# A change to a kernel

A Trainium2 kernel in raw Bass for eight cores. Each change is traced through the code before it is run; then its result is given, and at the end why.

## The inputs

From the reference program:

~~~python
kernel_name = 'mk_seq_postln_d1_jaxref_1024_78b8cc'
def setup_inputs(seed: int = 0):
    np.random.seed(seed)
    _w = jnp.asarray
    def _L0_attn_setup():
        import jax, jax.numpy as jnp
        import numpy as np
        from math import sqrt
        D_MODEL = 1024
        NUM_HEADS = 16
        MASK_VAL = -100000000.0
        def _proj_heads(x, w, h):
            d = w.shape[0] // h
            w = w.reshape(h, d, w.shape[1])
            return jnp.einsum('bsi,hdi->bhsd', x, w)
        key = jax.random.key(seed)
        k1, k2, k3, k4, k5 = jax.random.split(key, 5)
        scale = 1.0 / sqrt(D_MODEL)
        return {'in_features': jax.random.normal(k1, (2, 2048, D_MODEL), dtype=jnp.float32), 'q_proj_weight': jax.random.normal(k2, (D_MODEL, D_MODEL), dtype=jnp.float32) * scale, 'k_proj_weight': jax.random.normal(k3, (D_MODEL, D_MODEL), dtype=jnp.float32) * scale, 'v_proj_weight': jax.random.normal(k4, (D_MODEL, D_MODEL), dtype=jnp.float32) * scale, 'o_proj_weight': jax.random.normal(k5, (D_MODEL, D_MODEL), dtype=jnp.float32) * scale}
    _L0_attn_in = _L0_attn_setup()
    def _L0_ffn_setup():
        import jax, jax.numpy as jnp
        import numpy as np
        DIM = 1024
        def _reference_tuple_inner(x, W_r, W_k, W_v, mu_r, mu_k):
            B, T, C = x.shape
            x_prev = jnp.concatenate([jnp.zeros((B, 1, C), x.dtype), x[:, :-1, :]], axis=1)
            xr = mu_r * x + (1.0 - mu_r) * x_prev
            xk = mu_k * x + (1.0 - mu_k) * x_prev
            r = jax.nn.sigmoid(jnp.einsum('btc,dc->btd', xr, W_r))
            k = jnp.einsum('btc,dc->btd', xk, W_k)
            k_act = jnp.square(jax.nn.relu(k))
            out = r * jnp.einsum('btc,dc->btd', k_act, W_v)
            new_state = x[:, -1, :]
            return (out, new_state)
        key = jax.random.key(seed)
        ks = jax.random.split(key, 6)
        B, T, C = (8, 2048, DIM)
        x = jax.random.normal(ks[0], (B, T, C), dtype=jnp.float32)
        s = 1.0 / np.sqrt(C)
        W_r = jax.random.uniform(ks[1], (C, C), jnp.float32, -s, s)
        W_k = jax.random.uniform(ks[2], (C, C), jnp.float32, -s, s)
        W_v = jax.random.uniform(ks[3], (C, C), jnp.float32, -s, s)
        mu_r = jax.random.uniform(ks[4], (C,), jnp.float32)
        mu_k = jax.random.uniform(ks[5], (C,), jnp.float32)
        return {'x': x, 'W_r': W_r, 'W_k': W_k, 'W_v': W_v, 'mu_r': mu_r, 'mu_k': mu_k}
    _L0_ffn_in = _L0_ffn_setup()
    _d = {
        "L0_attn_in_features": _L0_attn_in["in_features"],
        "L0_attn_q_proj_weight": _L0_attn_in["q_proj_weight"],
        "L0_attn_k_proj_weight": _L0_attn_in["k_proj_weight"],
        "L0_attn_v_proj_weight": _L0_attn_in["v_proj_weight"],
        "L0_attn_o_proj_weight": _L0_attn_in["o_proj_weight"],
        "L0_ffn_W_r": _L0_ffn_in["W_r"],
        "L0_ffn_W_k": _L0_ffn_in["W_k"],
        "L0_ffn_W_v": _L0_ffn_in["W_v"],
        "L0_ffn_mu_r": _L0_ffn_in["mu_r"],
        "L0_ffn_mu_k": _L0_ffn_in["mu_k"],
    }
    _x0 = _d["L0_attn_in_features"]
    _d["L0_attn_in_features"] = jax.random.normal(jax.random.fold_in(jax.random.key(seed), 1), (16, 2048, 1024), dtype=_x0.dtype)
    del _x0
    return _d
~~~

## The kernel

This version passes the check below. Parts that the changes do not touch are left out, as marked.

~~~python
import numpy as np
import ml_dtypes
from contextlib import ExitStack
import concourse.bass as bass
import concourse.mybir as mybir
from concourse.bass_utils import run_bass_kernel_spmd
F32 = mybir.dt.float32
BF16 = mybir.dt.bfloat16
I32 = mybir.dt.int32
AF = mybir.ActivationFunctionType
ALU = mybir.AluOpType
SEQS = 2
T = 2048
D = 1024
NCH = 8
SPW = 512
NSP = T // SPW
G = SEQS * NSP
NPAIR = 8
EXP_BIAS = -12.0
EPS = 1e-5
MAGIC = float(0x5F3759DF)
WNAMES = ["wq", "wk", "wv", "wo", "wr", "wkf", "wvf"]
RING = 4
NP = 6
NR = 3
NU = 3
NB = 3
LAG = 2
XALT = (1,)
DENSE = 1.75
HALF = DENSE / 2
AGE = 4.0
class Ctr:
    def __init__(self, ctx, nc, name):
        self.h = ctx.enter_context(nc.semaphore(name))
        self.v = 0
    def inc(self, instr, by, when):
        instr.then_inc(self.h, by)
        self.v += by
        return (self, self.v, when)
class Lane:
    def __init__(self, eng, ctr):
        self.e = eng
        self.c = ctr
        self.seen = {}
        self.clock = 0.0
    def need(self, *toks):
        for t in toks:
            if t is None:
                continue
            c, v, when = t
            self.clock = max(self.clock, when)
            if self.seen.get(c, 0) < v:
                self.e.wait_ge(c.h, v)
                self.seen[c] = v
    def done(self, instr, us=0.0):
        self.clock += us
        return self.c.inc(instr, 1, self.clock + 0.1)
    def dma(self, ctr, instr, us):
        self.clock += 0.6
        return ctr.inc(instr, 16, self.clock + us)
def build_nc():
    nc = bass.Bass("TRN2", target_bir_lowering=False)
    x_h = nc.dram_tensor("x", [SEQS, T, D], F32, kind="ExternalInput").ap()
    xt_h = nc.dram_tensor("xt", [G, 128, NCH * SPW], F32, kind="ExternalInput").ap()
    w_h = {n: nc.dram_tensor(n, [2, 128, NCH * 512], F32, kind="ExternalInput").ap()
           for n in WNAMES}
    mur_h = nc.dram_tensor("mur", [128, 8], F32, kind="ExternalInput").ap()
    muk_h = nc.dram_tensor("muk", [128, 8], F32, kind="ExternalInput").ap()
    idf_h = nc.dram_tensor("idf", [128, 128], F32, kind="ExternalInput").ap()
    tri_h = nc.dram_tensor("tri", [128, 128], BF16, kind="ExternalInput").ap()
    y_h = nc.dram_tensor("y", [SEQS, T, D], F32, kind="ExternalOutput").ap()
    wscr = nc.dram_tensor("wscr", [14, 128, NCH * 512], BF16, kind="Internal").ap()
    ctx = ExitStack()
    with ctx:
        def sb(name, shape, dt):
            return ctx.enter_context(nc.sbuf_tensor(name, shape, dt))
        def ps(name, cols):
            return ctx.enter_context(nc.psum_tensor(name, [128, cols], F32))
        PE = Lane(nc.tensor, Ctr(ctx, nc, "s_pe"))
        VE = Lane(nc.vector, Ctr(ctx, nc, "s_ve"))
        SE = Lane(nc.scalar, Ctr(ctx, nc, "s_se"))
        GP = Lane(nc.gpsimd, Ctr(ctx, nc, "s_gp"))
        SY = Lane(nc.sync, None)
        ring = [sb(f"ring{i}", [128, NCH * 512], BF16) for i in range(RING)]
        Kt = sb("Kt", [128, NPAIR * T], BF16)
        Vt = sb("Vt", [128, 16 * D], BF16)
        xT_f = sb("xT", [128, NCH * SPW // 2], F32)
        xT_s = xT_f[:].bitcast(BF16)
        QO_f = [sb(f"QO{i}", [128, NPAIR * SPW // 2], F32) for i in range(2)]
        QO = [q[:].bitcast(BF16) for q in QO_f]
        P = sb("P", [128, NP * 1024], BF16)
        kact = sb("kact", [128, NCH * SPW], BF16)
        xT = [kact[:] if g in XALT else xT_s for g in range(G)]
        x1 = [sb(f"x1_{i}", [128, D], F32) for i in range(4)]
        x1c = [sb(f"x1c{i}", [128, SPW + 1], F32) for i in range(2)]
        lastc = sb("lastc", [128, NCH], F32)
        tmp = [sb(f"tmp{i}", [128, SPW], F32) for i in range(2)]
        xr = sb("xr", [128, NCH * SPW], BF16)
        xk = sb("xk", [128, NCH * SPW], BF16)
        krelu = [sb(f"krelu{i}", [128, SPW], F32) for i in range(2)]
        rbuf = [sb(f"rbuf{i}", [128, 512], F32) for i in range(NR)]
        rec = [sb(f"rec{i}", [128, 256], F32) for i in range(NB)]
        rb = [sb(f"rb{i}", [128, 512], F32) for i in range(NB)]
        u_s = [sb(f"u_s{i}", [128, 512], F32) for i in range(NU)]
        idf = sb("idf_s", [128, 128], F32)
        tri = sb("tri_s", [128, 128], BF16)
        ones = sb("ones", [128, 32], BF16)
        murs = sb("murs", [128, 8], F32)
        muks = sb("muks", [128, 8], F32)
        ln = {key: {n: sb(f"{n}_{key}", [128, w], F32) for n, w in
                    [("stats", 48), ("mv", 8), ("v", 4), ("h", 4), ("y", 4), ("t", 4)]} for key in "ab"}
        S = [ps(f"S{i}", 1024) for i in range(2)]
        PVb = ps("PVb", 512)
        DEN = ps("DEN", 512)
        DB = [ps(f"DB{i}", 512) for i in range(2)]
        cst = Ctr(ctx, nc, "cst")
        xts = [Ctr(ctx, nc, f"xts{i}") for i in range(2)]
        xtq = [Ctr(ctx, nc, f"xq{i}") for i in range(4)]
        wlq = [[Ctr(ctx, nc, f"wq{i}_{q}") for q in range(4)] for i in range(RING)]
        wlc = [Ctr(ctx, nc, f"wc{i}") for i in range(RING)]
        wlk = Ctr(ctx, nc, "wk")
        wst = [Ctr(ctx, nc, f"ws{i}") for i in range(RING)]
        xsl = [Ctr(ctx, nc, f"xl{i}") for i in range(4)]
        dgs = [Ctr(ctx, nc, f"dg{i}") for i in range(NB)]
        ysem = [Ctr(ctx, nc, f"ys{i}") for i in range(4)]
        tok = {}
        bg = []
        def later(lane, us, fn, *needs, first=False):
            piece = (lane, us, max([0.0] + [t[2] for t in needs if t]), fn, first)
            at = sum(p[4] for p in bg) if first else len(bg)
            bg.insert(at, piece)
        def have(key):
            while key not in tok:
                bg.pop(0)[3]()
            return tok[key]
        def fill(until):
            i = 0
            while i < len(bg):
                lane, us, at, fn, first = bg[i]
                if first or at < until - AGE:
                    us = 0.0
                if max(lane.clock, at) + us <= until + 0.3:
                    bg.pop(i)
                    fn()
                    i = 0
                else:
                    i += 1
        x1l = Vt[:, 0:2 * 520 * NCH].bitcast(F32)
        tml = Kt[:, 8192:8192 + 2 * SPW * NCH].bitcast(F32)
        banks = [DB[0][:], DB[1][:]]
        bank_free = {}
        dn = [0]
        def next_bank():
            return dn[0] % len(banks)
        def dense_bank():
            b = next_bank()
            dn[0] += 1
            PE.need(bank_free.get(b))
            return b
        HALVES = {"K0": [("wk", 0)], "K1": [("wk", 1)], "Q0": [("wq", 0)], "Q1": [("wq", 1)],
                  "V0": [("wv", 0)], "V1": [("wv", 1)], "O": [("wo", 0), ("wo", 1)],
                  "F": [("wkf", 0), ("wkf", 1)], "T": [], "T+Q1": [("wq", 1)],
                  "RV": [("wr", 0), ("wvf", 0), ("wr", 1), ("wvf", 1)]}
        def stages(g):
            p, n = g - 1, g + 1
            own = [("V1", g)] if g > 1 else []
            after = [("Q0", n), ("K0", n)] if n < G else []
            if n % NSP:
                after.append(("V0", n))
            return own + [("O", p), ("K1", g), ("T+Q1", p), ("F", p), ("RV", p)] + after
        START = ["Q1", "K1", "K0", "Q0", "V0", "V1"]
        order = [(st, 0) for st in START]
        for g in range(1, G):
            order += stages(g)
            if g + 1 < G and (g + 1) % NSP == 0:
                order.append(("V0", g + 1))
        order += [(st, G - 1) for st in ("O", "F", "RV")]
        uses = [w for st, _ in order for w in HALVES[st]]
        wfree = {}
        cast_at = [0.0]
        nxt = [0, 0]
        def wtile(n):
            e = n - (len(uses) - 2)
            return Kt[:, 4096 * e:4096 * e + 4096] if e >= 0 else ring[n % RING][:]
        def load_last():
            for n in (len(uses) - 2, len(uses) - 1):
                GP.need(tok[("pair_s", G - 1, 3)])
                tok[("w", n)] = GP.dma(wlk, GP.e.dma_start(
                    out=wtile(n), in_=wscr[2 * WNAMES.index(uses[n][0]) + uses[n][1]]), 8.0)
        def load_weight():
            n = nxt[0]
            if n >= len(uses) - 2:
                return
            nxt[0] += 1
            w, half = uses[n]
            slot = n % RING
            i = 2 * WNAMES.index(w) + half
            if n < RING:
                for q in range(4):
                    if q == 1 and n == 0:
                        load_xt(0)
                    cast_at[0] = max(cast_at[0], GP.clock) + 2.0
                    c = slice(1024 * q, 1024 * q + 1024)
                    tok[("wq", n, q)] = tok[("w", n)] = GP.dma(wlq[n][q], GP.e.dma_start(
                        out=ring[slot][:, c], in_=w_h[w][half, :, c]), cast_at[0] - GP.clock)
                def keep():
                    SY.need(*[tok[("wq", n, q)] for q in range(4)])
                    tok[("scr", w, half)] = SY.dma(
                        wst[slot], SY.e.dma_start(out=wscr[i], in_=ring[slot][:]), 6.0)
                later(SY, 0.1, keep, tok[("w", n)])
                return
            if n >= RING:
                GP.need(wfree[n - RING], have(("scr",) + uses[n - RING]))
            if uses.index((w, half)) == n:
                cast_at[0] = max(cast_at[0], GP.clock) + 10.0
                t = GP.dma(wlc[slot], GP.e.dma_start(out=ring[slot][:], in_=w_h[w][half]),
                           cast_at[0] - GP.clock)
                def keep():
                    SY.need(t)
                    tok[("scr", w, half)] = SY.dma(
                        wst[slot], SY.e.dma_start(out=wscr[i], in_=ring[slot][:]), 6.0)
                later(SY, 0.1, keep, t)
            else:
                GP.need(have(("scr", w, half)))
                t = GP.dma(wlc[slot], GP.e.dma_start(out=ring[slot][:], in_=wscr[i]), 8.0)
            tok[("w", n)] = t
            if n == len(START) - 1:
                load_xt(1)
        def take_weight():
            n = nxt[1]
            nxt[1] += 1
            return n
        def release_weight(n, t):
            wfree[n] = t
            later(GP, 0.5, load_weight, t)
        def evict(t, dst, src, *frees, relu=False):
            ve = max([VE.clock, t[2]] + [f[2] for f in frees if f]) + 0.74
            se = max([SE.clock, t[2]] + [f[2] for f in frees if f]) + 0.62
            if ve <= se:
                VE.need(t, *frees)
                return VE.done(nc.vector.tensor_scalar(out=dst, in0=src, scalar1=0.0, scalar2=None,
                                                       op0=ALU.max) if relu else
                               nc.vector.tensor_copy(out=dst, in_=src), 0.74)
            SE.need(t, *frees)
            return SE.done(nc.scalar.activation(out=dst, in_=src, func=AF.Relu) if relu else
                           nc.scalar.copy(out=dst, in_=src), 0.62)
        SY.dma(cst, nc.sync.dma_start(out=idf[:], in_=idf_h), 2.0)
        SY.dma(cst, nc.sync.dma_start(out=tri[:], in_=tri_h), 2.0)
        SY.dma(cst, nc.sync.dma_start(out=murs[:], in_=mur_h), 2.0)
        consts = SY.dma(cst, nc.sync.dma_start(out=muks[:], in_=muk_h), 2.0)
        ready = VE.done(nc.vector.memset(ones[:], 1.0))
        def load_xt(g):
            if g == 0:
                for q in range(4):
                    cast_at[0] = max(cast_at[0], GP.clock) + 2.0
                    c = slice(1024 * q, 1024 * q + 1024)
                    tok[("xt", g)] = t = GP.dma(xtq[q], GP.e.dma_start(
                        out=xT[g][:, c], in_=xt_h[g][:, c]), cast_at[0] - GP.clock)
                    tok[("xtq", g, 2 * q)] = tok[("xtq", g, 2 * q + 1)] = t
            elif g < G:
                if g in XALT:
                    GP.need(tok[("vfmm", g - 3)] if g > 3 else None)
                else:
                    GP.need(tok[("xtmm", g - 2 if g - 1 in XALT else g - 1)])
                cast_at[0] = max(cast_at[0], GP.clock) + 10.0
                tok[("xt", g)] = GP.dma(xts[g in XALT], GP.e.dma_start(out=xT[g], in_=xt_h[g]),
                                        cast_at[0] - GP.clock)
        def x_rows(g, u):
            s, c = divmod(g, NSP)
            return s, SPW * c + 128 * u
        def xtile(g, u):
            if g < G - 1:
                return x1[u][:]
            return (xT_f if u < 2 else QO_f[g % 2 ^ 1])[:, D * (u % 2):D * (u % 2) + D]
        def load_x(g, u):
            s, t0 = x_rows(g, u)
            if g < G - 1:
                SY.need(tok[("ystore", g - 1, u)] if g else tok[("xtmm", 0)])
            else:
                SY.need(tok[("xtmm", g)] if u < 2 else tok[("omm", g - 1)])
            tok[("x", g, u)] = SY.dma(xsl[u], SY.e.dma_start(out=xtile(g, u), in_=x_h[s, t0:t0 + 128, :]),
                                      6.0)
        xt_reads = {}
        def xt_read(g, t):
            xt_reads[g] = xt_reads.get(g, 0) + 1
            if xt_reads[g] < 24:
                return
            tok[("xtmm", g)] = t
            nx = g + 2 if g + 1 in XALT else g + 1
            if g not in XALT and nx not in XALT:
                later(GP, 0.6, lambda: load_xt(nx), t)
            if g == G - 1:
                for u in range(2):
                    later(SY, 0.6, lambda u=u: load_x(g, u), t)
        groups = [1]
        def dense_mm(b, lhs, rhs, cch):
            w = 128 // groups[0]
            for r in range(0, 128, w):
                mi = nc.tensor.matmul(out=b[r:r + w], lhsT=lhs[:, r:r + w], rhs=rhs,
                                      start=(cch == 0), stop=(cch == NCH - 1))
            return mi
        def qk_item(which, g, dch, wn, rel=True):
            c = g % NSP
            def run():
                b = dense_bank()
                if wn < RING:
                    PE.need(tok[("wq", wn, dch % 4)])
                else:
                    PE.need(have(("w", wn)))
                for cch in range(NCH):
                    if cch == NCH // 2:
                        PE.clock += HALF
                        yield
                    PE.need(tok.get(("xtq", g, cch), have(("xt", g))))
                    o = 1024 * (dch % 4) + 128 * cch
                    mi = dense_mm(banks[b], wtile(wn)[:, o:o + 128], xT[g][:, SPW * cch:SPW * cch + SPW], cch)
                t = PE.done(mi, HALF)
                xt_read(g, t)
                fill(t[2])
                if which == "Q":
                    old = tok.get(("omm", g - 2))
                    dst = QO[g % 2][:, SPW * dch:SPW * dch + SPW]
                else:
                    old = tok.get(("pair_s", g - 1, dch)) if c == 0 else None
                    dst = Kt[:, T * dch + SPW * c:T * dch + SPW * c + SPW]
                bank_free[b] = tok[(which, g, dch)] = evict(t, dst, banks[b], old)
# ... lines 329 to 331 left out
        def v_item(g, half, u, wn, rel=True):
            i = 4 * (g % NSP) + u
            def run():
                b = dense_bank()
# ... lines 336 to 344 left out
                bank_free[b] = tok[("V", g, half, u)] = evict(
                    t, Vt[:, D * i + 512 * half:D * i + 512 * half + 512], banks[b],
                    tok.get(("attn_mm", g - 1)) if g % NSP == 0 else None)
                xt_read(g, t)
                if u == 3 and rel:
                    release_weight(wn, t)
            return run
        def part(g, u):
            return (0, 1, 2, 3) if g < G - 1 else (0, 1) if u < 2 else (2, 3)
        def ln_rstd(key, g, us):
            c = slice(us[0], us[-1] + 1)
            var = ln[key]["mv"][:].rearrange("p (u k) -> p u k", k=2)[:, c, 1]
            V_ = nc.vector
            lnv, lnh, lny, lnt = [ln[key][n] for n in "vhyt"]
            VE.need(tok[(key, "aggr", g)])
            VE.need(VE.done(V_.tensor_scalar(out=lnv[:, c], in0=var, scalar1=EPS, scalar2=None,
                                             op0=ALU.add), 0.22))
# ... lines 362 to 369 left out
            for _ in range(3):
# ... lines 371 to 376 left out
                VE.need(t)
            tok[(key, "rstd", g, us)] = t
            for u in us:
                later(VE, 0.85, lambda u=u: ln_apply(key, g, u), t, first=g == G - 1)
        halves = {}
        def ln_stats(key, g, u, half, src):
            VE.need(src)
            t = VE.done(nc.vector.bn_stats(out=ln[key]["stats"][:, 12 * u + 6 * half:12 * u + 6 * half + 6],
                                           in_=xtile(g, u)[:, 512 * half:512 * half + 512]), 0.75)
            us = part(g, u)
            seen = halves.setdefault((key, g, us), [])
            seen.append(u)
            if seen.count(u) == 2:
                VE.need(t)
                tok[(key, "aggr", g)] = ta = VE.done(nc.vector.bn_aggr(
                    out=ln[key]["mv"][:, 2 * u:2 * u + 2], in_=ln[key]["stats"][:, 12 * u:12 * u + 12]), 0.25)
                if len(seen) == 2 * len(us):
                    later(VE, 3.0, lambda: ln_rstd(key, g, us), ta, first=g == G - 1)
        def ln_apply(key, g, u):
            VE.need(tok[(key, "rstd", g, part(g, u))])
            tok[(key, "x", g, u)] = t = VE.done(nc.vector.tensor_scalar(
                out=xtile(g, u), in0=xtile(g, u), scalar1=ln[key]["mv"][:, 2 * u:2 * u + 1],
                scalar2=ln[key]["y"][:, u:u + 1], op0=ALU.subtract, op1=ALU.mult), 0.82)
            if key == "b":
                later(SY, 0.6, lambda: store(g, u), t)
        def o_item(g, half, u, wn):
            def run():
# ... lines 404 to 420 left out
                bank_free[b] = tz = VE.done(
                    nc.vector.tensor_tensor(out=xtile(g, u)[:, 512 * half:512 * half + 512],
                                            in0=banks[b], in1=xtile(g, u)[:, 512 * half:512 * half + 512],
                                            op=ALU.add), 0.75)
                later(VE, 0.7, lambda: ln_stats("a", g, u, half, tz), tz)
                if u == 3:
                    release_weight(wn, t)
                    if half == 1:
                        tok[("omm", g)] = t
                        if g == G - 2:
                            for uu in range(2, 4):
                                later(SY, 0.6, lambda uu=uu: load_x(g + 1, uu), t)
            return run
        tn = [0]
        fn = [0]
        def t_item(g, ch, us):
            n = 128 * len(us)
            c0 = SPW * ch + 128 * us[0]
            def run():
                i = tn[0]
                tn[0] += 1
                k = i % 2
                if ch == 0 and us[0] == 0 and g % NSP == 0:
                    GP.need(tok[("mix", i - 1)] if i else None)
                    tok[("lastc", g)] = GP.done(nc.gpsimd.memset(lastc[:], 0.0), 0.1)
                b = dense_bank()
                for u in us:
                    PE.need(have(("a", "x", g, u)))
                    v = 128 * (u - us[0])
                    mi = nc.tensor.transpose(out=banks[b][:, v:v + 128],
                                             in_=xtile(g, u)[:, 128 * ch:128 * ch + 128],
                                             identity=idf[:])
                t = PE.done(mi, 0.11 * len(us))
                fill(t[2])
                bank_free[b] = tc = evict(t, x1c[k][:, 1:n + 1], banks[b][:, 0:n],
                                          have(("mix", i - 2)) if i > 1 else None)
                def change():
                    GP.need(tc, tok.get(("lastc", g)))
                    t0 = GP.done(nc.gpsimd.tensor_copy(out=x1c[k][:, 0:1], in_=lastc[:, ch:ch + 1]), 0.25)
                    GP.need(t0)
                    GP.done(nc.gpsimd.tensor_copy(out=lastc[:, ch:ch + 1],
                                                  in_=x1c[k][:, n:n + 1]), 0.35)
                    tt = GP.done(nc.gpsimd.tensor_tensor(
                        out=tmp[k][:, 0:n], in0=x1c[k][:, 1:n + 1], in1=x1c[k][:, 0:n],
                        op=ALU.subtract), 0.1 + n / 512)
                    later(VE, 0.1 + n / 750, lambda: mixk(tt), tt)
                def mixk(tt):
                    VE.need(tt, tok.get(("fmm", g - 1)))
                    tok[("mixed", g, us, ch)] = VE.done(nc.vector.scalar_tensor_tensor(
                        out=xk[:, c0:c0 + n], in0=tmp[k][:, 0:n], scalar=muks[:, ch:ch + 1],
                        in1=x1c[k][:, 0:n], op0=ALU.mult, op1=ALU.add), 0.1 + n / 750)
                    later(VE, 0.1 + n / 750, mixr)
                def mixr():
                    VE.need(tok.get(("rmm", g - 1)))
                    tok[("xr", g, us, ch)] = tok[("mix", i)] = VE.done(nc.vector.scalar_tensor_tensor(
                        out=xr[:, c0:c0 + n], in0=tmp[k][:, 0:n], scalar=murs[:, ch:ch + 1],
                        in1=x1c[k][:, 0:n], op0=ALU.mult, op1=ALU.add), 0.1 + n / 750)
# ... lines 478 to 480 left out
        def t_last(ch, us):
            g = G - 1
            n = 128 * len(us)
            v = 128 * us[0]
            c0 = SPW * ch + v
            x1k = x1l[:, 520 * ch + v:520 * ch + v + n + 1]
            tmk = tml[:, SPW * ch + v:SPW * ch + v + n]
            def run():
# ... lines 489 to 494 left out
                for u in us:
                    PE.need(have(("a", "x", g, u)))
                    w = 128 * (u - us[0])
                    mi = nc.tensor.transpose(out=banks[b][:, w:w + 128],
                                             in_=xtile(g, u)[:, 128 * ch:128 * ch + 128],
                                             identity=idf[:])
                t = PE.done(mi, 0.11 * len(us))
                fill(t[2])
                bank_free[b] = tc = evict(t, x1k[:, 1:n + 1], banks[b][:, 0:n], tok[("attn_mm", g)])
                def change():
                    GP.need(tc, tok[("edge", g)], tok.get(("x1l", ch)))
                    tok[("x1l", ch)] = tc
                    tt = GP.done(nc.gpsimd.tensor_tensor(
                        out=tmk, in0=x1k[:, 1:n + 1], in1=x1k[:, 0:n], op=ALU.subtract), 0.1 + n / 512)
                    later(VE, 0.1 + n / 750, lambda: mixk(tt), tt, first=True)
                def mixk(tt):
                    VE.need(tt, tok.get(("fmm", g - 1)))
                    tok[("mixed", g, us, ch)] = VE.done(nc.vector.scalar_tensor_tensor(
                        out=xk[:, c0:c0 + n], in0=tmk, scalar=muks[:, ch:ch + 1],
                        in1=x1k[:, 0:n], op0=ALU.mult, op1=ALU.add), 0.1 + n / 750)
                    later(VE, 0.1 + n / 750, mixr, first=True)
                def mixr():
                    VE.need(tok.get(("rmm", g - 1)))
                    tok[("xr", g, us, ch)] = VE.done(nc.vector.scalar_tensor_tensor(
                        out=xr[:, c0:c0 + n], in0=tmk, scalar=murs[:, ch:ch + 1],
                        in1=x1k[:, 0:n], op0=ALU.mult, op1=ALU.add), 0.1 + n / 750)
# ... lines 521 to 523 left out
        def f_item(g, kch, us, wn):
            n = 128 * len(us)
            v = 128 * us[0]
            def run():
# ... lines 528 to 554 left out
        def rv_item(g, half, u, wr_n, wv_n):
# ... lines 556 to 578 left out
            def run_v():
# ... lines 580 to 596 left out
                def resid():
                    VE.need(tg)
                    xh = xtile(g, u)[:, 512 * half:512 * half + 512]
                    tok[("rfree", n)] = tw = VE.done(
                        nc.vector.scalar_tensor_tensor(out=xh, in0=rbuf[n % NR][:], scalar=0.5,
                                                       in1=xh, op0=ALU.mult, op1=ALU.add), 0.77)
                    later(VE, 0.7, lambda: ln_stats("b", g, u, half, tw), tw)
# ... lines 604 to 611 left out
        def store(g, u):
            s, t0 = x_rows(g, u)
            SY.need(tok[("b", "x", g, u)])
            tok[("ystore", g, u)] = ty = SY.dma(
                ysem[u], SY.e.dma_start(out=y_h[s, t0:t0 + 128, :], in_=xtile(g, u)), 5.0)
            if g + 1 < G - 1:
                later(SY, 0.1, lambda: load_x(g + 1, u), ty)
        pend = []
        bn = [0]
        pn = [0]
        def s_unit(g, t, js):
            unit = []
            for j in js:
                d = j - 4 * (g % NSP)
                q0 = 128 * d if d > 0 else 0
                n = SPW - q0
# ... lines 628 to 631 left out
                for hh in range(2):
                    r = slice(64 * hh, 64 * hh + 64)
                    mi = nc.tensor.matmul(
# ... lines 635 to 637 left out
                        start=True, stop=True)
                unit.append((g, t, j, k, d, q0, PE.done(mi, n / 2400 + 0.05)))
            tok[("pair_s", g, t)] = unit[-1][-1]
            if (g, t) == (G - 1, 3) and js[-1] == 4 * NSP - 1:
                later(GP, 1.2, load_last, unit[-1][-1])
            for (g, t, j, k, d, q0, ts) in unit:
                n = SPW - q0
                SE.need(ts, tok.get(("pv", k - NP)))
                s3 = S[k % 2][:].rearrange("p (h w) -> p h w", w=512)[:, :, 0:n]
                p0 = 1024 * (k % NP)
# ... lines 648 to 651 left out
            def mask():
                k0 = unit[0][3]
                VE.need(tok[("exp", k0)], tok[("exp", k0 + 1)], consts)
                p0 = 1024 * (k0 % NP)
                p4 = P[:, p0:p0 + 2048].rearrange("p (h w) -> p h w", w=512)[:, :, 0:128]
                tok[("mask", k0)] = tok[("mask", k0 + 1)] = VE.done(nc.vector.tensor_tensor(
                    out=p4, in0=p4, in1=tri[:].rearrange("p (h w) -> p h w", w=128).to_broadcast([128, 4, 128]), op=ALU.mult), 0.5)
# ... lines 659 to 661 left out
        def pv_unit():
            unit = pend.pop(0)
            for (g, t, j, k, d, q0, ts) in unit:
                first, last = j == 0, j == 4 * (g % NSP) + 3
                PE.need(have(("mask", k)) if d >= 0 else tok[("exp", k)],
                        tok[("V", g, t // 4, d)] if d >= 0 else None,
                        tok.get("pvfree") if first else None)
                p0 = 1024 * (k % NP)
                for r in range(0, 128, 32):
                    h0 = 512 * (r // 64)
                    nc.tensor.matmul(out=PVb[r:r + 32, q0:SPW],
                                     lhsT=Vt[:, D * j + 128 * t + r:D * j + 128 * t + r + 32],
                                     rhs=P[:, p0 + h0:p0 + h0 + SPW - q0],
                                     start=first, stop=last)
                PE.clock += (SPW - q0) / 2400
            for (g, t, j, k, d, q0, ts) in unit:
                first, last = j == 0, j == 4 * (g % NSP) + 3
                PE.need(tok.get("denfree") if first else None, ready)
                p0 = 1024 * (k % NP)
                if (g, t) == (G - 1, NPAIR - 1):
                    for r in range(0, 128, 32):
                        h0 = 512 * (r // 64)
                        mi = nc.tensor.matmul(out=DEN[r:r + 32, q0:SPW], lhsT=ones[:],
                                              rhs=P[:, p0 + h0:p0 + h0 + SPW - q0],
                                              start=first, stop=last)
                    PE.clock += (SPW - q0) / 2400
                    continue
                for hh in range(2):
                    for m in range(2):
                        lo = max(q0, 256 * m)
                        if lo >= 256 * m + 256:
                            continue
                        r = 64 * hh + 32 * m
                        mi = nc.tensor.matmul(
                            out=DEN[r:r + 32, lo - 256 * m:256], lhsT=ones[:],
                            rhs=P[:, p0 + 512 * hh + lo - q0:p0 + 512 * hh + 256 * m + 256 - q0],
                            start=first, stop=d == 2 * m + 1)
                PE.clock += min(256, SPW - q0) / 2400
            tm = PE.done(mi, 0.02)
            for (g, t, j, k, d, q0, ts) in unit:
                tok[("pv", k)] = tm
            if last:
                tok[("pv_last", g, t)] = tm
                if t == NPAIR - 1:
                    tok[("attn_mm", g)] = tm
                if (g, t) == (G - 1, NPAIR - 1):
                    last_pair(g, t, tm)
                else:
                    epilogue(g, t, tm)
        def last_pair(g, t, tm):
            VE.need(tm, have(("O", pn[0] - NB)))
            b = pn[0] % NB
            for u in range(4):
                c = slice(128 * u, 128 * u + 128)
                tr = VE.done(nc.vector.reciprocal(out=rb[b][:, c], in_=DEN[:, c]), 0.92)
                VE.need(tr)
                tok[("Olast", u)] = VE.done(nc.vector.tensor_tensor(
                    out=QO[g % 2][:, SPW * t + 128 * u:SPW * t + 128 * u + 128],
                    in0=PVb[:, c], in1=rb[b][:, c], op=ALU.mult), 0.3)
        def epilogue(g, t, tm):
# ... lines 722 to 728 left out
            def spread():
                SY.need(tr, have(("O", n - NB)) if n >= NB else None)
                for hh in range(2):
                    for m in range(2):
                        r = 64 * hh + 32 * m
                        for q in (64 * hh, 64 * hh + 32):
                            tb = SY.dma(dgs[b], SY.e.dma_start(
                                out=rb[b][q:q + 32, 256 * m:256 * m + 256],
                                in_=rec[b][r:r + 32, :]), 3.0)
                tok[("rb", n)] = tb
                later(GP, 1.3, lambda: scale(tb), tb)
            def scale(tb):
                GP.need(tb, tu)
                tok[("O", n)] = to = GP.done(nc.gpsimd.tensor_tensor(
                    out=QO[g % 2][:, SPW * t:SPW * t + SPW], in0=u_s[i][:], in1=rb[b][:],
                    op=ALU.mult), 1.35)
                tok[("Opair", g, t)] = to
                if all(("Opair", g, tt) in tok for tt in range(NPAIR)):
                    tok[("Oall", g)] = to
            later(SY, 0.6, spread, tr)
        def attn_items(g):
            out = []
            c = g % NSP
            for t in range(NPAIR):
                for j in range(0, 4 * c + 4, 2):
                    n = sum((1 if jj < 4 * c else (4 * c + 4 - jj) / 4) for jj in (j, j + 1))
                    def run(t=t, j=j):
                        unit = s_unit(g, t, (j, j + 1))
                        pend.append(unit)
                        if len(pend) > LAG:
                            pv_unit()
                    def starts(t=t, j=j):
                        k = bn[0]
                        own = [("Q", g, t), ("K", g, t)] if j >= 4 * c else [("Q", g, t)]
                        if any(key not in tok for key in own):
                            return float("inf")
                        at = [tok[key][2] for key in [("exp", k - 2)] + own if key in tok]
                        at += [tok[("exp", k - 1)][2] - 0.25] if k else []
                        if len(pend) == LAG:
                            blk = pend[0][-1]
                            at.append(tok[("exp", blk[3])][2] + (0.6 if blk[4] >= 0 else 0) - 0.5)
                            if any(("V", gg, tt // 4, d) not in tok
                                   for (gg, tt, _, _, d, _, _) in pend[0] if d >= 0):
                                return float("inf")
                            if pend[0][0][2] == 0 and "pvfree" in tok:
                                at.append(tok["pvfree"][2] - 0.5)
                                at.append(tok["denfree"][2] - 1.0)
                        return max(at)
                    out.append((0.535 * n + 0.2, starts, run))
            return out
        def dense_items(st, g):
            if st == "T+Q1":
                ts, qs = dense_items("T", g), dense_items("Q1", g + 1)
                return [it for i in range(4) for it in (*ts[2 * i:2 * i + 2], qs[i])]
            wn = [take_weight() for _ in HALVES[st]]
            def at(*keys):
                def starts():
                    return max([tok[k][2] if k in tok else PE.clock + 4.0 for k in keys]
                               + [t[2] for t in [bank_free.get(next_bank())] if t])
                return starts
            if st[0] in ("Q", "K"):
                h = int(st[1])
                def free(dch):
                    ok = at(("w", wn[0]), ("xt", g))
                    def starts():
                        if st[0] == "K" and g and g % NSP == 0 and ("pv_last", g - 1, dch) not in tok:
                            return float("inf")
                        return ok()
                    return starts
                return [(DENSE, free(dch), qk_item(st[0], g, dch, wn[0]))
                        for dch in range(4 * h, 4 * h + 4)]
            if st[0] == "V":
                return [(DENSE, at(("w", wn[0]), ("xt", g)), v_item(g, int(st[1]), u, wn[0]))
                        for u in range(4)]
            if st == "O":
                return [(DENSE, at(("w", wn[h]), ("Oall", g), ("x", g, u)), o_item(g, h, u, wn[h]))
                        for u in range(4) for h in range(2)]
            us = part(g, 0)
            if st == "T":
                return [(0.7, lambda: at(("a", "x", g, 3), *([("mix", tn[0] - 2)] if tn[0] > 1 else []))(),
                         t_item(g, ch, us)) for ch in range(NCH)]
            if st == "F":
                return [(DENSE, at(("w", wn[kch // 4]), *[("mixed", g, us, ch) for ch in range(NCH)]),
                         f_item(g, kch, us, wn[kch // 4])) for kch in range(NCH)]
            out = []
            for h in range(2):
                for u in range(4):
                    r, v = rv_item(g, h, u, wn[2 * h], wn[2 * h + 1])
                    out += [(DENSE, at(("w", wn[2 * h])), r), (DENSE, at(("w", wn[2 * h + 1])), v)]
            return out
        def last_items():
            g = G - 1
            for i in range(4):
                banks.append(S[i // 2][:, 512 * (i % 2):512 * (i % 2) + 512])
                bank_free[2 + i] = tok[("exp", bn[0] - 2 + i // 2)]
            dn[0] = 0
            wo, wf, wrv = [[take_weight() for _ in HALVES[st]] for st in ("O", "F", "RV")]
            a, b = part(g, 0), part(g, 2)
            def o(us):
                return [o_item(g, h, u, wo[h]) for u in us for h in range(2)]
            def t(us):
                return [t_last(ch, us) for ch in range(NCH)]
            def f(us):
                return [f_item(g, kch, us, wf[kch // 4]) for kch in range(NCH)]
            def rv(us):
                return [it for h in range(2) for u in us
                        for it in rv_item(g, h, u, wrv[2 * h], wrv[2 * h + 1])]
            return o(a) + o(b) + t(a) + f(a) + t(b) + rv(a) + f(b) + rv(b)
        def merge(att, den, halves=False):
            part_done = []
            groups[0] = 4 if att else 1
            ia = idn = 0
            left = sum(w for w, _, _ in den)
            owed = 0.0
            while ia < len(att) or idn < len(den) or part_done:
                if ia == len(att):
                    turn = False
                elif not part_done and idn == len(den):
                    turn = True
                else:
                    wa = max(0.0, att[ia][1]() - PE.clock)
                    wd = 0.0 if part_done else max(0.0, den[idn][1]() - PE.clock)
                    turn = owed <= 0.0
                    if wa > wd + 0.3:
                        turn = False
                    elif wd > wa + 0.3:
                        turn = True
                if turn:
                    att[ia][2]()
                    owed = min(max(owed, -DENSE), DENSE) + left * att[ia][0] / sum(w for w, _, _ in att[ia:])
                    ia += 1
                else:
                    if part_done:
                        w, steps = part_done.pop()
                    else:
                        w, _, f = den[idn]
                        idn += 1
                        steps = f()
                        if halves:
                            next(steps)
                            w /= 2
                            part_done.append((w, steps))
                    if not part_done:
                        for _ in steps:
                            pass
                    left -= w
                    owed -= w
                fill(PE.clock)
        for _ in range(RING):
            load_weight()
        at_once = lambda: 0.0
        held = {st: take_weight() for st in START}
        def first_items(st, g):
            h, rel = int(st[1]), g == 1 or st in START[:2]
            if st[0] == "V":
                return [(DENSE, at_once, v_item(g, h, u, held[st], rel=rel)) for u in range(4)]
            return [(DENSE, at_once, qk_item(st[0], g, 4 * h + q, held[st], rel=rel)) for q in range(4)]
        merge([], [it for st in START for it in first_items(st, 0)])
        for u in range(4):
            load_x(0, u)
        merge(attn_items(0), [it for st in START[2:5] for it in first_items(st, 1)])
        for g in range(1, G):
            merge(attn_items(g), (first_items("V1", 1) if g == 1 else []) +
                  [it for st, n in stages(g) for it in dense_items(st, n)],
                  halves=g % NSP == NSP - 1)
            if g + 1 < G and (g + 1) % NSP == 0:
                while pend:
                    pv_unit()
                merge([], dense_items("V0", g + 1))
        while pend:
            pv_unit()
        merge([], [(DENSE, at_once, it) for it in last_items()])
        while bg:
            bg.pop(0)[3]()
        for yy in ysem:
            nc.sync.wait_ge(yy.h, yy.v)
            nc.tensor.wait_ge(yy.h, yy.v)
    return nc
_NC_CACHE = {}
def _get_nc():
    if "nc" not in _NC_CACHE:
        _NC_CACHE["nc"] = build_nc()
    return _NC_CACHE["nc"]
def _w_layout(w):
    wt = np.asarray(w, np.float32).T
    return np.ascontiguousarray(
        wt.reshape(8, 128, 2, 512).transpose(2, 1, 0, 3).reshape(2, 128, 8 * 512))
def _wt_layout(w):
    wt = np.asarray(w, np.float32).T
    return np.ascontiguousarray(
        wt.reshape(8, 128, 2, 4, 128).transpose(2, 1, 3, 0, 4).reshape(2, 128, 8 * 512))
def kernel(L0_attn_in_features, L0_attn_q_proj_weight, L0_attn_k_proj_weight,
           L0_attn_v_proj_weight, L0_attn_o_proj_weight, L0_ffn_W_r,
           L0_ffn_W_k, L0_ffn_W_v, L0_ffn_mu_r, L0_ffn_mu_k):
    x = np.ascontiguousarray(np.asarray(L0_attn_in_features, dtype=np.float32))
    ws = {
        "wq": _wt_layout(L0_attn_q_proj_weight),
        "wk": _wt_layout(L0_attn_k_proj_weight),
        "wv": _w_layout(L0_attn_v_proj_weight),
        "wo": _w_layout(L0_attn_o_proj_weight),
        "wr": _w_layout(L0_ffn_W_r),
        "wkf": _wt_layout(L0_ffn_W_k),
        "wvf": _w_layout(L0_ffn_W_v),
    }
    mur = np.ascontiguousarray(np.asarray(L0_ffn_mu_r, np.float32).reshape(8, 128).T)
    muk = np.ascontiguousarray(np.asarray(L0_ffn_mu_k, np.float32).reshape(8, 128).T)
    tri = np.triu(np.ones((128, 128), dtype=np.float32)).astype(ml_dtypes.bfloat16)
    consts = {
        "mur": mur, "muk": muk,
        "idf": np.eye(128, dtype=np.float32),
        "tri": tri,
    }
    nc = _get_nc()
    in_maps = []
    for i in range(8):
# ... lines 944 to 948 left out
        m.update(consts)
        in_maps.append(m)
    res = run_bass_kernel_spmd(nc, in_maps, core_ids=list(range(8)))
    return np.concatenate([np.asarray(res.results[i]["y"]) for i in range(8)],
                          axis=0)
~~~

## The check

Each version is built for the chip and then run in the instruction-level simulator with its race detector on. The run must end, and the outputs must be finite and agree with the reference within bounds. A version can fail by a data race, a semaphore race, a deadlock, NaN or inf, wrong values, a read of memory that it has not written, or a refusal by the build. The simulator fills memory that was never written with NaN and refuses most reads of bytes that still belong to an earlier tile. The race detector takes semaphore waits and drains, with what follows from them, as order. Queue order serves between TensorE's matmuls and transposes, except in the row-tile case below; on another engine it does not order a compute instruction's write after an earlier compute instruction's read, whatever the distance. It also counts as data races, when nothing orders them, two engines on one PSUM bank and 32-partition quadrant, reads included; two matmuls from different row tiles of one tiling mode into one bank and quadrant; and two Pool instructions in which different Q7 cores both read or both write the same 16 partitions, the cores being counted from each operand's start partition. A wait on an engine's compute instruction covers its earlier compute instructions. Most reads of SBUF or PSUM bytes last written under another tensor's name are refused, padding included.

## Change 1, to the kernel above

~~~diff
--- before.py
+++ after.py
@@ -161,21 +161,35 @@
             return b
         HALVES = {"K0": [("wk", 0)], "K1": [("wk", 1)], "Q0": [("wq", 0)], "Q1": [("wq", 1)],
                   "V0": [("wv", 0)], "V1": [("wv", 1)], "O": [("wo", 0), ("wo", 1)],
-                  "F": [("wkf", 0), ("wkf", 1)], "T": [], "T+Q1": [("wq", 1)],
+                  "F": [("wkf", 0), ("wkf", 1)], "T": [],
                   "RV": [("wr", 0), ("wvf", 0), ("wr", 1), ("wvf", 1)]}
+        def items_of(g):
+            r, p, n = g - 2, g - 1, g + 1
+            def of(span, text):
+                return [(st, span) for st in text.split()]
+            def pairs(ts, side):
+                return [it for two in zip(ts, side) for it in two] + ts[len(side):] + side[len(ts):]
+            out = of(r, "F " * 8 + "RV " * 16) if r >= 0 else []
+            o, t = of(p, "O " * 8), of(p, "T " * 8)
+            k, q = of(n, "K0 " * 4 + "K1 " * 4), of(n, "Q0 " * 4 + "Q1 " * 4)
+            v = of(n, "V0 " * 4 + "V1 " * 4)
+            if n == G:
+                out += of(g, "Q1 " * 4 + "V1 " * 4) + o + t + of(p, "F " * 8 + "RV " * 16)
+            elif n % NSP == 0:
+                out += of(g, "Q1 " * 4 + "V1 " * 4) + o + q[:2] + pairs(t, q[2:]) + k
+            elif n % NSP == NSP - 1:
+                out += k + o + q[:2] + pairs(t, q[2:4] + v[:4])
+            else:
+                out += k + o + q + pairs(t, v)
+            return out
         def stages(g):
-            p, n = g - 1, g + 1
-            own = [("V1", g)] if g > 1 else []
-            after = [("Q0", n), ("K0", n)] if n < G else []
-            if n % NSP:
-                after.append(("V0", n))
-            return own + [("O", p), ("K1", g), ("T+Q1", p), ("F", p), ("RV", p)] + after
+            return list(dict.fromkeys(items_of(g)))
         START = ["Q1", "K1", "K0", "Q0", "V0", "V1"]
-        order = [(st, 0) for st in START]
+        order = [(st, 0) for st in START] + [("K1", 1), ("Q1", 1)]
         for g in range(1, G):
             order += stages(g)
             if g + 1 < G and (g + 1) % NSP == 0:
-                order.append(("V0", g + 1))
+                order += [("V0", g + 1), ("V1", g + 1)]
         order += [(st, G - 1) for st in ("O", "F", "RV")]
         uses = [w for st, _ in order for w in HALVES[st]]
         wfree = {}
@@ -777,9 +791,6 @@
                     out.append((0.535 * n + 0.2, starts, run))
             return out
         def dense_items(st, g):
-            if st == "T+Q1":
-                ts, qs = dense_items("T", g), dense_items("Q1", g + 1)
-                return [it for i in range(4) for it in (*ts[2 * i:2 * i + 2], qs[i])]
             wn = [take_weight() for _ in HALVES[st]]
             def at(*keys):
                 def starts():
@@ -886,15 +897,15 @@
         merge([], [it for st in START for it in first_items(st, 0)])
         for u in range(4):
             load_x(0, u)
-        merge(attn_items(0), [it for st in START[2:5] for it in first_items(st, 1)])
+        merge(attn_items(0), [it for st in START[2:] for it in first_items(st, 1)]
+              + dense_items("K1", 1) + dense_items("Q1", 1))
         for g in range(1, G):
-            merge(attn_items(g), (first_items("V1", 1) if g == 1 else []) +
-                  [it for st, n in stages(g) for it in dense_items(st, n)],
-                  halves=g % NSP == NSP - 1)
+            lists = {key: iter(dense_items(*key)) for key in stages(g)}
+            merge(attn_items(g), [next(lists[key]) for key in items_of(g)], halves=g % NSP == NSP - 1)
             if g + 1 < G and (g + 1) % NSP == 0:
                 while pend:
                     pv_unit()
-                merge([], dense_items("V0", g + 1))
+                merge([], dense_items("V0", g + 1) + dense_items("V1", g + 1))
         while pend:
             pv_unit()
         merge([], [(DENSE, at_once, it) for it in last_items()])
~~~

### Trace

**Step 1. The hunks.**
- Hunk 1: `"T+Q1"` leaves `HALVES`. `items_of(g)` lists the dense items one by one, and `stages(g)` is its first-occurrence order. `order` gains `("K1",1), ("Q1",1)`, and `("V1",g+1)` at the sequence boundary. This touches `uses`, ring slots `n % RING`, `wtile`, `wfree` and the issue order of all accesses to `Kt`, `Vt`, `xT`, `QO`, `x1`, `xk`, `xr`, `kact`.
- Hunk 2: the `"T+Q1"` branch of `dense_items` goes; it held no wait.
- Hunk 3: merge 0 runs K0, Q0, V0, V1, K1, Q1 of span 1; each later merge draws its items from per-stage iterators; the boundary merge runs V0 and V1.
No new buffer, bank, semaphore, shape or operand form appears.

**Step 2. The schedule (G = 8, NSP = 4).**
- g=1: K(2), O0, Q(2), T0 paired with V(2).
- g=2: F0, RV0, K(3), O1, two Q0(3), T1 paired with two Q0(3) and V0(3).
- g=3: F1, RV1, Q1(3), V1(3), O2, two Q0(4), T2 paired with the other Q(4), K(4); then the flush and V0(4), V1(4).
- g=4: F2, RV2, K5, O3, Q5, T3/V5. g=5 is alike; g=6 follows g=2.
- g=7: F5, RV5, Q1(7), V1(7), O6, T6, F6, RV6.
Every span gets 8 K, 8 Q and 8 V items, so `xt_reads` reaches 24, and the iterator lengths 4, 8, 8, 8, 16 match the list counts.

**Step 3. Do weights arrive in the order taken?** `lists` is built in `stages(g)` order, as is `order`; the prefix START, K1(1), Q1(1) matches merge 0. In merge 0, `rel` is true for g == 1, so uses 2 to 5 are released; uses 0 and 1 were released at g = 0, which frees slots 0 and 1 for uses 4 and 5, and uses 6 and 7 follow the release of 2 and 3. Use 6 is `("wk",1)`, first seen at n = 1, so it reloads from `wscr` behind `have(("scr", w, half))`. `load_weight` waits on `wfree[n - RING]`. At g=2 the stage order is K0, K1, O (two halves), Q0, T, V0, and at most wo0, wo1, wq0, wv0 are live: four slots suffice. The last two uses are still `wr1`, `wvf1` in `Kt[:, 0:8192]`, behind `pair_s(7,3)`.

**Step 4. `xT` and the `kact` alias.** `xT[1]` is `kact`. All span-1 projections end in merge 0; F0, which fills `kact`, now runs in merge 2, later than before, and its eviction waits on its own matmul token, which covers earlier TensorE reads. `load_xt(2)` is queued by `xt_read(0)`; `load_xt(3)` by `xtmm(2)` at the last V(2) of merge 1; `load_xt(4)` by the last V1(3) in merge 3, before Q0(4). Each waits on `xtmm`, so `xT_s` is never overwritten under a read. The key `("xt", g)` is reachable through `have` each time.

**Step 5. Is `x1` loaded before O reads it?** O1 in merge 2 needs `("x",1,u)`, which comes from `store(0,u)` after RV0's LayerNorm; RV0 precedes O1 in that merge, and `load_x` waits on `ystore`. Span 7 uses `xT_f` and `QO_f[0]`: `xtmm(7)` after V1(7), `omm(6)` after O6, both in merge 7. The wait in `o_item` is left out. RV0's `resid` updates `x1` in merge 2, while T0 read it in merge 1; RV0's later TensorE token covers the transposes.

**Step 6. `xk`, `xr`, `lastc`.** T1's `mixk` uses `tok.get(("fmm", 0))` and `mixr` uses `("rmm", 0)`. F0 and RV0 run earlier in merge 2, so both tokens exist. At g=7 the order F5, RV5, O6, T6, F6, RV6 holds the same chain. The T order 0 to 6 is unchanged, so `lastc` carries over as before. F(r) finds `mixed` from the previous merge.

**Step 7. `QO`.** Q(n) writes `QO[n % 2]` with `old = tok.get(("omm", n - 2))`. Q2 follows O0, Q0(3) follows O1, Q(4) follows O2, and so on. Q1(3) in merge 3 writes pairs 4 to 7 of `QO[1]`, read only after `("Q",3,t)` exists, since `starts` returns inf until then; `omm(1)` dates from merge 2. Could both sides wait at inf? Q1(g) and V1(g) never return inf, and they precede K(4) in the list. When K(4,dch) is at inf awaiting `pv_last(3,dch)`, attention has all its Q, K, V and proceeds; no stall there.

**Step 8. K(4) against attention 3.** K(4,dch) overwrites `Kt[:, T*dch : T*dch+512]`, read by S matmuls of pair dch, j = 0 to 3. Earlier only dch 0 to 3 ran in merge 3; now dch 4 to 7 do. For dch = 7, `pv_last(3,7)` appears only at the flush after the merge, as `LAG` = 2 units stay in `pend`. So `starts` stays inf until attention is exhausted; then `if ia == len(att): turn = False` runs the item regardless. The question is whether it is ordered. `pair_s(3,7)` was set by the last `s_unit`, and `old = tok.get(("pair_s", g - 1, dch)) if c == 0` passes it to `evict`. The pending units read `P` and `Vt`, not `Kt`. The write is ordered. For dch ≤ 6, `pv_last` implies the final `pair_s`. With `halves` true the item starts only after that gate.

**Step 9. V writes.** V(n) for n % 4 ≠ 0 writes blocks `4*(n%4)+u` of `Vt`, beyond those attention n−1 reads; their previous readers (attention 3, for spans 5 to 7) lie before the item's own matmul on TensorE. V1(3) and V1(7) write columns 512 to 1023 of blocks 12 to 15, read by pairs 4 to 7 under `tok[("V", g, t // 4, d)]`. V0(4) and V1(4) run after `while pend: pv_unit()`, with `attn_mm(3)` present. For off-diagonal blocks no V token is waited on, but the diagonal wait in an earlier span covered them on TensorE.

**Step 10. Banks and tiling.** `dense_bank` waits on `bank_free`; the boundary merge uses `groups[0] = 1` as V0 did, and V1 has the same form. K(n) at c ≠ 0 writes columns that attention n−1 does not read.

**Step 11. Build-time lookups.** `have` empties `bg` and raises if a key never comes. O(p) needs `Oall(p)`, which follows two attention units of the next merge, or for O3 the flush after merge 3; O now sits at position 9 or later in the list, behind more items than before, and its `at` penalises early choice. `("w", wn)` depends on prior releases, traced in step 3. The deciding lines of `o_item`, `f_item`, `rv_item`, `qk_item` (release) and `v_item` are left out.

**Step 12. Weighing.** No printed line yields a fault. The riskiest new access is the eviction of K(4,7) into `Kt` at the end of merge 3, closed by `old = tok.get(("pair_s", g - 1, dch))`. The remaining risk is a `tok.get` in an omitted body returning nothing under the new order, which would show as a data race. The forecast is a pass.

Verdict before the run: it passes the check (chance of passing: 77 in 100).

### Result

The version failed with a semaphore race.

~~~text
SemaphoreRace: DVE (I-23744) waits for semaphore $136 xl0 >= 112, which can be met by SP (I-23580) (incremented it to 112) and also by SP (I-23650) (incremented it to 128): on hardware the wait may pass after either.
~~~

## Trying a fix

`xl0` is `xsl[0]`, which gains 16 for each load of `x` tile 0. The count 112 is the seventh load, span 6 (SP I-23580), and 128 is span 7 (I-23650). DVE waits for 112, likely in the left-out part of `o_item`. For span 7 with `u < 2`, `load_x` waits only on `("xtmm", 7)`. Formerly the last span-7 projection was a Q1 item behind O6 and T6, whose transposes follow DVE's wait. In `items_of(7)`, `out += of(g, "Q1 " * 4 + "V1 " * 4) + o + t` ends the reads before O6, so neither that wait nor span 6's increment orders the new one. A repair can supply either order. Waiting for span 6's load in `load_x` keeps the new item order. The same wait serves `xl1` and, for tiles 2 and 3, does not rest on `omm`.

~~~diff
--- before.py
+++ after.py
@@ -294,5 +294,6 @@
                 SY.need(tok[("ystore", g - 1, u)] if g else tok[("xtmm", 0)])
             else:
-                SY.need(tok[("xtmm", g)] if u < 2 else tok[("omm", g - 1)])
+                SY.need(have(("x", g - 1, u)),
+                        tok[("xtmm", g)] if u < 2 else tok[("omm", g - 1)])
             tok[("x", g, u)] = SY.dma(xsl[u], SY.e.dma_start(out=xtile(g, u), in_=x_h[s, t0:t0 + 128, :]),
                                       6.0)
~~~

SP now passes the full count of span 6's load before it issues span 7's, so 128 comes after the increments that 112 counts, for all four tiles. `have` also issues a span 6 load still queued behind its store. That load needs only `ystore(5, u)`, whose chain does not depend on span 7's load, so no cycle of waits is seen. No space or total count changes. The main risk is another race that this one hid, in a left-out body or in the last span. Chance of passing: 77 in 100.

The patched version passed the check.

The run confirms that the wait on span 6's load closes the reported race; the patched version was not run on a chip. It cures the fault and keeps the new item order. It gives up any overlap of the two loads of one tile, and holds SP's later work meanwhile. That `o_item` holds the wait is a guess at left-out lines. `load_last` also puts two loads on `wlk` with no printed wait between; the left-out waits in `rv_item` deserve a look.

## Why change 1 failed

An increment that a `>=` wait does not count is safe when ordered after the wait or after the increments it counted. Spans 1 to 6 had that through `ystore`; for tiles 0 and 1 span 7 had it only because O6 and T6 came ahead of the last Q1(7): the T6 transposes, and the `bank_free` waits of the projections after O6, follow VectorE's work in O6. The Trainium skill, "DMA: Bandwidth & Descriptors", says a later DMA's early engine completions can fill the count, so a chip could read an incomplete `x1[0]`.

The trace in hindsight. Step 5 stood on the spot: "`xtmm(7)` after V1(7), `omm(6)` after O6, both in merge 7." It checked that the destinations of span 7 were free and assumed that was all the load needed. It never counted `xsl[u]`. Its "`load_x` waits on `ystore`" is true of span 1, which it was tracing; for span 7 the `else` branch leaves that chain while still incrementing the same `xsl[u]`. Step 2 had already listed "Q1(7), V1(7), O6", and the printed add in `o_item` shows that VectorE reads `xtile(g, u)`. Comparing with the old order, O6 before K1(7) and Q1(7), would have shown the lost order.

Step 3's stage order for g=2 omits F0 and RV0, which come first; RV holds four halves. Step 12's "No printed line yields a fault" is false.

To carry over. When a reorder moves the token that releases a DMA, check its completion semaphore as well as its destination. If the semaphore is shared with an earlier DMA, whichever buffer that one fills, write out the counts and find what orders the new issue after the earlier DMA's waiter or after the earlier DMA's completion.
